# A change to a kernel

A Trainium2 kernel in Tile. Each change is traced through the code before it is run; then its result is given, and at the end why.

## The inputs

From the reference program:

~~~python
kernel_name = 'mk_cond_resid_d2_seqx_r4_64bf8c'
~~~

The reference program's inputs, by name, type and shape:

~~~text
x: float32 [16, 256, 512]
cond_2048: float32 [16, 512]
L0_cond_W_emb: float32 [512, 1024]
L0_cond_b_emb: float32 [1024]
L0_cond_g_norm: float32 [512]
L0_cond_W_qkv: float32 [512, 1536]
L0_cond_g_q: float32 [32]
L0_cond_g_k: float32 [32]
L0_cond_W_out: float32 [512, 512]
L1_cond_W_ih: float32 [512, 1536]
L1_cond_W_hh: float32 [512, 1536]
L1_cond_b_ih: float32 [1536]
L1_cond_b_hh: float32 [1536]
~~~

## The kernel

This version passes the check below.

~~~python
from contextlib import ExitStack
import concourse.bass as bass
import concourse.tile as tile
from concourse import mybir
from concourse.masks import make_identity
from concourse._compat import with_exitstack
F32 = mybir.dt.float32
AF = mybir.ActivationFunctionType
ALU = mybir.AluOpType
AX = mybir.AxisListType
PSUM = bass.MemoryType.PSUM
P = 128
EPS = 1e-6
@with_exitstack
def kernel_body(
    ctx: ExitStack,
    tc: tile.TileContext,
    x: bass.AP,
    cond: bass.AP,
    w_emb: bass.AP,
    b_emb: bass.AP,
    g_norm: bass.AP,
    w_qkv: bass.AP,
    g_q: bass.AP,
    g_k: bass.AP,
    w_out: bass.AP,
    w_ih: bass.AP,
    w_hh: bass.AP,
    b_ih: bass.AP,
    b_hh: bass.AP,
    out: bass.AP,
):
    nc = tc.nc
    B, T, D = x.shape
    H = 16
    DH = D // H
    KC = D // P
    NT = T // P
    HG = P // DH
    NG = H // HG
    assert (B, T, D, KC, NT, HG, NG) == (16, 256, 512, 4, 2, 4, 4)
    const = ctx.enter_context(tc.tile_pool(name="const", bufs=1))
    wpool = ctx.enter_context(tc.tile_pool(name="weights", bufs=1))
    ident = const.tile([P, P], F32, name="ident")
    make_identity(nc, ident)
    eps = const.tile([P, 1], F32, name="eps")
    nc.vector.memset(eps, EPS)
    oT = const.tile([P, KC, T, B], F32, name="oT")
    wo = const.tile([P, KC, D], F32, name="wo")
    xin = ctx.enter_context(tc.tile_pool(name="xin", bufs=4))
    ada_a = const.tile([P, KC, B], F32, name="ada_a")
    ada_s = const.tile([P, KC, B], F32, name="ada_s")
    gq_col = const.tile([P, 1], F32, name="gq_col")
    gk_col = const.tile([P, 1], F32, name="gk_col")
    b_rows = const.tile([P, 4, P], F32, name="b_rows")
    cond_sb = const.tile([KC * B, P], F32, name="cond_sb")
    for k in range(KC):
        (nc.scalar, nc.sync)[k % 2].dma_start(
            cond_sb[k * B : (k + 1) * B, :], cond[:, k * P : (k + 1) * P]
        )
    h0T = const.tile([P, KC, B], F32, name="h0T")
    cols = const.tile([P, 38], F32, name="cols")
    work = ctx.enter_context(ExitStack())
    p1 = work.enter_context(tc.tile_pool(name="p1", bufs=1))
    p2 = work.enter_context(tc.tile_pool(name="p2", bufs=2))
    small = work.enter_context(tc.tile_pool(name="small", bufs=4))
    ps_lg = ctx.enter_context(tc.tile_pool(name="ps_lg", bufs=1, space=PSUM))
    ps = ctx.enter_context(tc.tile_pool(name="ps", bufs=1, space=PSUM))
    rows = p1.tile([12, P], F32, tag="qkn", name="rows", bufs=4)
    nc.scalar.dma_start(rows[0:8, :], b_emb.rearrange("(m c) -> m c", c=P))
    nc.scalar.dma_start(rows[8:12, :], g_norm.rearrange("(m c) -> m c", c=P))
    rows_b = p1.tile([26, P], F32, tag="qkn", name="rows_b", bufs=4)
    for r, g in ((0, g_q), (1, g_k)):
        nc.scalar.dma_start(
            rows_b[r : r + 1, :].rearrange("o (i d) -> o i d", d=DH),
            g.rearrange("(o i d) -> o i d", o=1, i=1).to_broadcast([1, HG, DH]),
        )
    nc.scalar.dma_start(rows_b[2:14, :], b_ih.rearrange("(m c) -> m c", c=P))
    nc.scalar.dma_start(rows_b[14:26, :], b_hh.rearrange("(m c) -> m c", c=P))
    x_tiles = {}
    def load_x(b):
        xt = p2.tile([P, NT, D], F32, tag="x", name=f"x_{b}")
        nc.sync.dma_start(xt, x[b].rearrange("(n p) d -> p n d", p=P))
        x_tiles[b] = xt
    load_x(0)
    we = wpool.tile([P, KC, 2 * D], F32, tag="w_a", name="we")
    wq = wpool.tile([P, KC, 3 * D], F32, tag="w_b", name="wq")
    for i in range(2):
        for k in range(KC):
            c = slice(i * (D // 2), (i + 1) * (D // 2))
            nc.sync.dma_start(
                we[:, k, :].rearrange("p (h c) -> p h c", h=2)[:, :, c],
                w_emb[k * P : (k + 1) * P, :].rearrange("p (h c) -> p h c", h=2)[:, :, c],
            )
        for k in range(2 * i, 2 * i + 2):
            nc.sync.dma_start(wq[:, k, 0 : 2 * D], w_qkv[k * P : (k + 1) * P, 0 : 2 * D])
    load_x(1)
    for k in range(KC):
        nc.sync.dma_start(wq[:, k, 2 * D :], w_qkv[k * P : (k + 1) * P, 2 * D :])
    qT = p1.tile([P, NG, T], F32, name="qT")
    kT = p1.tile([P, NG, T], F32, name="kT")
    def tile_ps(name, bank, shape=(P, D)):
        pool = ps if len(bank) == 1 else ps_lg
        return pool.tile(list(shape), F32, tag=bank, name=name)
    class Rsqrt:
        def __init__(self, ss, n, w, name):
            self.ss, self.n, self.w, self.name = ss, n, w, name
        def tile(self, tag):
            return small.tile([P, self.w], F32, tag=f"{tag}{self.w}", name=f"{tag}_{self.name}")
        def first(self):
            self.m = self.tile("m")
            nc.vector.tensor_scalar(self.m, self.ss, 1.0 / self.n, EPS, ALU.mult, ALU.add)
            self.y0 = self.tile("y0")
            nc.scalar.activation(self.y0, self.ss, AF.Ln, bias=eps, scale=1.0 / self.n)
            nc.scalar.activation(self.y0, self.y0, AF.Exp, scale=-0.5)
        def second(self):
            u = self.tile("u")
            nc.vector.scalar_tensor_tensor(u, self.y0, -0.5, self.y0, ALU.mult, ALU.mult)
            nc.vector.tensor_tensor(u, u, self.m, ALU.mult)
            y = self.tile("y")
            nc.vector.scalar_tensor_tensor(y, u, 1.5, self.y0, ALU.add, ALU.mult)
            return y
    class Batch:
        pass
    batches = [Batch() for _ in range(B)]
    def norm_first(b, parts=range(NT)):
        if parts[0] == 0:
            batches[b].xs = p1.tile([P, NT, D], F32, tag="xs", name=f"xs_{b}")
            batches[b].ssx = small.tile([P, NT], F32, tag="ssx", name=f"ssx_{b}")
            batches[b].rs = Rsqrt(batches[b].ssx, D, NT, f"x{b}")
        for n in parts:
            nc.scalar.activation(
                batches[b].xs[:, n, :], x_tiles[b][:, n, :], AF.Square,
                accum_out=batches[b].ssx[:, n : n + 1],
            )
    def norm_apply(b, rstd):
        for n in range(NT):
            nc.vector.tensor_scalar(
                batches[b].xs[:, n, :], x_tiles[b][:, n, :], rstd[:, n : n + 1],
                None, ALU.mult,
            )
        batches[b].xnT = p1.tile([P, KC, T], F32, tag="xnT", name=f"xnT_{b}", bufs=2)
        if 0 < b and b + 2 < B:
            load_x(b + 2)
    R, QR = 2, P // 2
    def turn_block(dst, src):
        for r in range(R):
            q = slice(QR * r, QR * r + QR)
            nc.tensor.transpose(dst[r], src[q], ident[q, q])
    def turn_x(b, banks):
        tps = [tile_ps(f"tpx_{b}_{r}", banks[r], (P, KC, NT, QR)) for r in range(R)]
        for c in range(KC):
            for n in range(NT):
                turn_block(
                    [tp[:, c, n, :] for tp in tps], batches[b].xs[:, n, c * P : (c + 1) * P]
                )
        return tps
    def put_x(b, r, tps, chunks=range(KC), engine=nc.vector):
        for c in chunks:
            a, s = ada_a[:, c, b : b + 1], ada_s[:, c, b : b + 1]
            dst = batches[b].xnT[:, c, :].rearrange("p (n r q) -> p n r q", n=NT, r=R)[:, :, r]
            if engine is nc.scalar:
                nc.scalar.activation(dst, tps[r][:, c], AF.Identity, bias=s, scale=a)
            else:
                nc.vector.tensor_scalar(dst, tps[r][:, c], a, s, ALU.mult, ALU.add)
    def project(b, n, s, ks, a):
        if isinstance(a, str):
            a = tile_ps(f"qkv_{b}_{n}_{s}", a)
        for k in ks:
            for j in range(4):
                nc.tensor.matmul(
                    a[32 * j : 32 * j + 32, :],
                    batches[b].xnT[:, k, n * P + 32 * j : n * P + 32 * j + 32],
                    wq[:, k, s * D : (s + 1) * D],
                    start=(k == 0),
                    stop=(k == KC - 1),
                )
        return a
    def square(b, n, s, a):
        sq = p1.tile([P, D], F32, tag="sq", name=f"sq_{b}_{n}_{s}")
        nc.scalar.activation(sq, a, AF.Square)
        return sq
    def sum_heads(ss, s, sq):
        nc.vector.tensor_reduce(ss[:, s, :], sq.rearrange("p (h d) -> p h d", d=DH), AX.X, ALU.add)
    def put_v(b, n, a):
        if n == 0:
            batches[b].v = p2.tile([P, NT, D], F32, tag="v", name=f"v_{b}")
        nc.scalar.copy(batches[b].v[:, n, :], a)
    def norm_qk(b, n, accs, rstd):
        out = []
        for s in range(2):
            qk = p1.tile([P, H, DH], F32, tag="qkn", name=f"qkn_{b}_{n}_{s}", bufs=4)
            nc.vector.tensor_tensor(
                qk,
                accs[s].rearrange("p (h d) -> p h d", d=DH),
                rstd[:, s * H : (s + 1) * H].unsqueeze(2).to_broadcast([P, H, DH]),
                ALU.mult,
            )
            out.append(qk.rearrange("p h d -> p (h d)"))
        return out
    def turn_qk(b, n, normed, banks):
        tps = [tile_ps(f"tpqk_{b}_{n}_{r}", banks[r], (P, 2, NG, QR)) for r in range(R)]
        for s in range(2):
            for c in range(NG):
                turn_block([tp[:, s, c, :] for tp in tps], normed[s][:, c * P : (c + 1) * P])
        return tps
    def put_qk(n, r, tps, engine):
        for s, (dst, g) in enumerate(((qT, gq_col), (kT, gk_col))):
            dst = dst[:, :, n * P + QR * r : n * P + QR * r + QR]
            if engine is nc.scalar:
                nc.scalar.activation(dst, tps[r][:, s], AF.Copy, scale=g)
            else:
                nc.vector.tensor_scalar(dst, tps[r][:, s], g, None, ALU.mult)
    class Group:
        pass
    def logits(b, g):
        w = Group()
        w.b, w.g = b, g
        w.lg = [
            ps_lg.tile([P, NT, T], F32, tag=f"lg{i}", name=f"lg_{b}_{g}_{i}") for i in range(HG)
        ]
        for n in range(NT):
            for i in range(HG):
                r = slice(i * DH, (i + 1) * DH)
                nc.tensor.matmul(
                    w.lg[i][:, n, :],
                    qT[r, g, n * P : (n + 1) * P],
                    kT[r, g, :],
                    start=True,
                    stop=True,
                )
        w.turned = []
        w.neg = small.tile([P, HG, NT], F32, tag="neg", name=f"neg_{b}_{g}")
        w.den = small.tile([P, HG, NT], F32, tag="den", name=f"den_{b}_{g}")
        w.rden = small.tile([P, HG, NT], F32, tag="rden", name=f"rden_{b}_{g}")
        w.attn = [None] * HG
        return w
    def maxima(w, heads):
        for i in heads:
            nc.vector.tensor_reduce(w.neg[:, i, :], w.lg[i], AX.X, ALU.max, negate=True)
    def exps(w, heads):
        for i in heads:
            a = p1.tile([P, NT, T], F32, tag="attn", name=f"attn_{w.b}_{w.g}_{i}", bufs=8)
            for n in range(NT):
                nc.scalar.activation(
                    a[:, n, :], w.lg[i][:, n, :], AF.Exp,
                    bias=w.neg[:, i, n : n + 1], accum_out=w.den[:, i, n : n + 1],
                )
            w.attn[i] = a
    def normalize(w, heads=range(HG), engine=nc.gpsimd):
        r = slice(heads[0], heads[-1] + 1)
        nc.vector.reciprocal(w.rden[:, r, :], w.den[:, r, :])
        for i in heads:
            for n in range(NT):
                engine.tensor_scalar(
                    w.attn[i][:, n, :], w.attn[i][:, n, :], w.rden[:, i, n : n + 1], 1.0,
                    ALU.mult, ALU.mult,
                )
    def turn_pair(w, pair, banks):
        if pair == 0:
            w.attnT = p1.tile([P, HG, NT, T], F32, tag="attnT", name=f"attnT_{w.b}_{w.g}")
        tps = [tile_ps(f"tpa_{w.b}_{w.g}_{pair}_{r}", banks[r], (P, R, NT, NT, QR)) for r in range(R)]
        for i in range(R):
            for n in range(NT):
                for k in range(NT):
                    turn_block(
                        [tp[:, i, k, n, :] for tp in tps],
                        w.attn[R * pair + i][:, n, k * P : (k + 1) * P],
                    )
        w.turned += tps
    def turn(w, banks=("lg0", "lg1", "lg2", "lg3")):
        if w is None:
            return
        for pair in range(HG // R):
            turn_pair(w, pair, banks[R * pair : R * pair + R])
    def put_turned_bank(w, i, engine):
        h, r = i // R * R, i % R
        dst = w.attnT[:, h : h + R].rearrange("p h k (n r c) -> p h k n r c", n=NT, r=R)[:, :, :, :, r]
        (nc.scalar.copy if engine is nc.scalar else nc.vector.tensor_copy)(dst, w.turned[i])
    def put_turned(w, engines):
        if w is None:
            return
        for i, e in enumerate(engines):
            put_turned_bank(w, i, nc.scalar if e == "a" else nc.vector)
    def weigh(w, bank):
        if w is None:
            return
        v = batches[w.b].v
        w.o = tile_ps(f"o_{w.b}_{w.g}", bank, (P, T))
        for k in range(NT):
            for i in range(HG):
                h = w.g * HG + i
                nc.tensor.matmul(
                    w.o[i * DH : (i + 1) * DH, :],
                    v[:, k, h * DH : (h + 1) * DH],
                    w.attnT[:, i, k, :],
                    start=(k == 0),
                    stop=(k == NT - 1),
                )
    def put_weighed(w, engine=nc.scalar):
        if w is None:
            return
        (nc.scalar.copy if engine is nc.scalar else nc.vector.tensor_copy)(oT[:, w.g, :, w.b], w.o)
    class Stats:
        def __init__(self, b, n):
            self.b, self.n = b, n
            self.ss = small.tile([P, 2, H], F32, tag="ssqk", name=f"ssqk_{b}_{n}")
            self.rs = Rsqrt(self.ss.rearrange("p s h -> p (s h)"), DH, 2 * H, f"qk{b}_{n}")
        def square(self, s, a):
            return square(self.b, self.n, s, a)
        def add(self, s, sq):
            sum_heads(self.ss, s, sq)
    def slot0(b, w, prev, st):
        m = b + 1
        if b == 0:
            project(b, 1, 2, range(1, KC), st.v1)
            maxima(w, range(HG))
            exps(w, range(HG))
            norm_apply(2, batches[2].rs.second())
            put_v(b, 1, st.v1)
            st.q = project(m, 0, 0, range(KC), "A")
            tpx = turn_x(2, "YZ")
            for r in range(R):
                put_x(2, r, tpx)
            st.s0 = Stats(m, 0)
            st.s0.add(0, st.s0.square(0, st.q))
            st.k = project(m, 0, 1, (0, 1), "X")
            normalize(w)
            return
        put_v(b, 1, st.v1)
        st.q = project(m, 0, 0, range(KC), "A")
        tpx = turn_x(b + 2, "YZ") if b + 2 < B else None
        maxima(w, range(HG))
        exps(w, range(HG))
        st.s0 = Stats(m, 0)
        sq = st.s0.square(0, st.q)
        turn(prev)
        if tpx:
            put_x(b + 2, 0, tpx)
        put_turned(prev, "vava")
        st.k = project(m, 0, 1, (0, 1), "X")
        if tpx:
            put_x(b + 2, 1, tpx)
        st.s0.add(0, sq)
        normalize(w)
        weigh(prev, "Y")
        put_weighed(prev)
    def slot1(b, w, prev, st):
        m = b + 1
        project(m, 0, 1, (2, 3), st.k)
        st.q1 = project(m, 1, 0, (0, 1, 2), "Z")
        maxima(w, range(HG))
        exps(w, range(HG))
        sq = st.s0.square(1, st.k)
        turn(prev)
        put_turned(prev, "vava")
        project(m, 1, 0, (3,), st.q1)
        st.s0.add(1, sq)
        if b + 3 < B:
            norm_first(b + 3, (0,))
        st.s0.rs.first()
        st.s1 = Stats(m, 1)
        st.sq = st.s1.square(0, st.q1)
        weigh(prev, "Y")
        put_weighed(prev)
        st.rstd = st.s0.rs.second()
        normalize(w)
    def slot2(b, w, prev, st):
        m = b + 1
        k = project(m, 1, 1, range(KC), "Y")
        maxima(w, range(HG))
        st.qk0 = norm_qk(m, 0, (st.q, st.k), st.rstd)
        st.v0 = project(m, 0, 2, (0,), "A")
        exps(w, range(HG))
        st.s1.add(0, st.sq)
        sq = st.s1.square(1, k)
        turn(prev)
        put_turned(prev, "vava")
        project(m, 0, 2, (1,), st.v0)
        st.s1.add(1, sq)
        if b + 3 < B:
            norm_first(b + 3, (1,))
        st.s1.rs.first()
        if b + 3 < B:
            batches[b + 3].rs.first()
        weigh(prev, "X")
        put_weighed(prev)
        if b == 0:
            for c in range(KC):
                d = wo[:, c, c * P : (c + 1) * P]
                nc.vector.tensor_tensor(d, d, ident, ALU.add)
        elif b <= 4:
            i = b - 1
            wide = small.tile([P, KC, 32], F32, tag="wide", name=f"wide_{i}", bufs=1)
            c0 = (0, 4, 8, 20)[i]
            nc.vector.tensor_copy(
                wide, cols[:, 14 + c0 : 18 + c0].unsqueeze(2).to_broadcast([P, KC, 32])
            )
            nc.vector.transpose(b_rows[:, i, :], wide.rearrange("p q b -> p (q b)"))
        st.accs = (st.q1, k)
        st.rstd = st.s1.rs.second()
        normalize(w)
    def slot3(b, w, prev, st):
        m = b + 1
        project(m, 0, 2, (2, 3), st.v0)
        st.v1 = project(m, 1, 2, (0, 1), "X")
        maxima(w, range(HG))
        qk1 = norm_qk(m, 1, st.accs, st.rstd)
        tq0 = turn_qk(m, 0, st.qk0, "ZY")
        if b + 3 < B:
            rstd = batches[b + 3].rs.second()
        exps(w, range(HG))
        put_qk(0, 0, tq0, nc.vector)
        put_qk(0, 1, tq0, nc.scalar)
        put_v(m, 0, st.v0)
        turn(prev)
        put_turned(prev, "vava")
        tq1 = turn_qk(m, 1, qk1, "ZY")
        project(m, 1, 2, (2, 3), st.v1)
        put_qk(1, 0, tq1, nc.vector)
        put_qk(1, 1, tq1, nc.scalar)
        if b + 3 < B:
            norm_apply(b + 3, rstd)
        normalize(w)
        weigh(prev, "A")
        put_weighed(prev)
        if m == B - 1:
            put_v(m, 1, st.v1)
    TI = 16
    first = []
    def project_first(k):
        if k == 0:
            first.extend(tile_ps(f"first_{i}", f"lg{i}", (P, 2, TI * B)) for i in range(KC // 2))
        for m in range(KC):
            for j in range(4):
                nc.tensor.matmul(
                    first[m // 2][32 * j : 32 * j + 32, m % 2, :],
                    wo[:, k, m * P + 32 * j : m * P + 32 * j + 32],
                    oT[:, k, 0:TI, :].rearrange("p t b -> p (t b)"),
                    start=(k == 0 and m % 2 == 0),
                    stop=(k == KC - 1),
                    skip_group_check=True,
                )
    def last_batch(prev):
        b, before = B - 1, None
        w = logits(b, 0)
        for g in range(NG):
            if before:
                weigh(before, "Z")
            turn_pair(prev, 0, "AX")
            maxima(w, (0, 1))
            exps(w, (0, 1))
            if before:
                put_weighed(before, nc.vector)
            turn_pair(prev, 1, "YZ")
            maxima(w, (2, 3))
            exps(w, (2, 3))
            put_turned_bank(prev, 0, nc.vector)
            normalize(w, (0, 1))
            put_turned_bank(prev, 2, nc.vector)
            put_turned_bank(prev, 1, nc.scalar)
            put_turned_bank(prev, 3, nc.scalar)
            if g < NG - 1:
                normalize(w, (2, 3))
                before, prev, w = prev, w, logits(b, g + 1)
        project_first(0)
        project_first(1)
        normalize(w, (2,), nc.vector)
        normalize(w, (3,))
        turn_pair(w, 0, ("lg2", "lg3"))
        turn_pair(w, 1, "AX")
        weigh(prev, "Z")
        put_turned(w, "vava")
        put_weighed(prev)
        weigh(w, "Y")
        put_weighed(w, nc.vector)
        project_first(2)
        project_first(3)
    E = mybir.EngineType
    E = mybir.EngineType
    ORDERED = {E.PE, E.DVE, E.Activation, E.Pool}
    with tc.manual_schedule(engines=ORDERED):
        nc.scalar.preload_act_table_set("natural_log_exp_and_others")
        st = Batch()
        pe = tile_ps("ps_emb", "Z", (P, 2, P))
        nc.vector.memset(pe, 0.0)
        tp = tile_ps("tp_h0", "lg2", (P, KC, B))
        nc.tensor.transpose(
            tp.rearrange("p k b -> p (k b)"), cond_sb, ident[: KC * B, : KC * B]
        )
        nc.vector.tensor_copy(h0T, tp)
        tp = tile_ps("tp_rows", "lg3")
        nc.tensor.transpose(tp[:, :12], rows, ident[:12, :12])
        nc.vector.tensor_copy(cols[:, :12], tp[:, :12])
        b_cols = cols[:, 0:8].rearrange("p (h m) -> p h m", h=2)
        norm_first(0)
        batches[0].rs.first()
        norm_apply(0, batches[0].rs.second())
        def embed(i):
            for k in range(KC):
                for j in range(4):
                    nc.tensor.matmul(
                        pe[32 * j : 32 * j + B, i, :],
                        h0T[:, k, :],
                        we[:, k, :].rearrange("p (h m j c) -> p j h m c", h=2, j=4, c=32)[
                            :, j, :, 2 * i : 2 * i + 2
                        ],
                        start=(k == 0),
                        stop=(k == KC - 1),
                    )
            emb = small.tile([P, 2, 2, 32], F32, tag="emb", name=f"emb_{i}", bufs=1)
            m = slice(2 * i, 2 * i + 2)
            nc.vector.transpose(emb.rearrange("p h m b -> p (h m b)"), pe[:, i, :])
            bias = [b_cols[:, h, m].unsqueeze(2).to_broadcast([P, 2, B]) for h in range(2)]
            nc.vector.tensor_tensor(emb[:, 0, :, 0:B], emb[:, 0, :, 0:B], bias[0], ALU.add)
            nc.vector.scalar_tensor_tensor(
                ada_a[:, m], emb[:, 0, :, 0:B], 1.0,
                cols[:, 8 + 2 * i : 10 + 2 * i].unsqueeze(2).to_broadcast([P, 2, B]),
                ALU.add, ALU.mult,
            )
            nc.vector.tensor_tensor(ada_s[:, m], emb[:, 1, :, 0:B], bias[1], ALU.add)
        def put_x0(c):
            put_x(0, 0, tpx, (c,))
            put_x(0, 1, tpx, (c,), nc.scalar)
        def q_and_k(k, halves=range(NT)):
            for n in halves:
                for i in range(2):
                    accs[n][i] = project(0, n, i, (k,), accs[n][i])
        tpx = turn_x(0, ("lg0", "lg1"))
        embed(0)
        put_x0(0)
        put_x0(1)
        accs = [["A", "X"], ["lg2", "lg3"]]
        q_and_k(0)
        q_and_k(1, (0,))
        embed(1)
        q_and_k(1, (1,))
        put_x0(2)
        put_x0(3)
        q_and_k(2)
        q_and_k(3)
        load_x(2)
        nc.sync.dma_start(wo, w_out.rearrange("(k p) n -> p k n", p=P))
        wih = wpool.tile([P, KC, 3 * D], F32, tag="w_a", name="wih")
        for k in range(KC):
            nc.sync.dma_start(wih[:, k, :], w_ih[k * P : (k + 1) * P, :])
        v = project(0, 0, 2, range(KC), "Y")
        s0, s1 = Stats(0, 0), Stats(0, 1)
        s0.add(0, s0.square(0, accs[0][0]))
        s0.add(1, s0.square(1, accs[0][1]))
        s0.rs.first()
        s1.add(0, s1.square(0, accs[1][0]))
        rstd = s0.rs.second()
        s1.add(1, s1.square(1, accs[1][1]))
        s1.rs.first()
        qk = norm_qk(0, 0, accs[0], rstd)
        rstd = s1.rs.second()
        norm_first(1)
        batches[1].rs.first()
        tp = tile_ps("tp_rows_b", "lg0")
        nc.tensor.transpose(tp[:, :26], rows_b, ident[:26, :26])
        tq = turn_qk(0, 0, qk, "AX")
        st.v1 = project(0, 1, 2, (0,), "Z")
        qk = norm_qk(0, 1, accs[1], rstd)
        nc.vector.tensor_copy(cols[:, 12:], tp[:, :26])
        bcols = cols[:, 14:38]
        nc.vector.tensor_tensor(bcols[:, 0:8], bcols[:, 0:8], bcols[:, 12:20], ALU.add)
        nc.vector.tensor_scalar(gq_col, cols[:, 12:13], DH ** -0.5, None, ALU.mult)
        nc.vector.tensor_copy(gk_col, cols[:, 13:14])
        norm_apply(1, batches[1].rs.second())
        put_qk(0, 0, tq, nc.vector)
        put_qk(0, 1, tq, nc.scalar)
        put_v(0, 0, v)
        tq = turn_qk(0, 1, qk, ("lg2", "lg3"))
        tpx = turn_x(1, ("lg0", "lg1"))
        put_qk(1, 0, tq, nc.vector)
        put_qk(1, 1, tq, nc.scalar)
        put_x(1, 0, tpx)
        put_x(1, 1, tpx, engine=nc.scalar)
        norm_first(2)
        batches[2].rs.first()
        prev = None
        for b in range(B - 1):
            for g in range(NG):
                w = logits(b, g)
                (slot0, slot1, slot2, slot3)[g](b, w, prev, st)
                prev = w
        last_batch(prev)
    TG = P // B
    xins = {}
    def in_blocks(a, i, j, s):
        a = a[:, i * TG : (i + 1) * TG, :].rearrange("b (s i) (q j c) -> s j b i q c", s=2, j=4, c=32)
        return a[s, j]
    def load_block(i):
        if i < T // TG:
            xins[i] = xin.tile([P, TG // 2, KC, 32], F32, tag="xin", name=f"xin_{i}")
            for j in range(4):
                for s in range(2):
                    r = 32 * j + B * s
                    nc.sync.dma_start(xins[i][r : r + B], in_blocks(x, i, j, s))
    for i in range(4):
        load_block(i)
    whh = wpool.tile([P, KC, 3 * D], F32, tag="w_b", name="whh")
    for k in range(KC):
        nc.sync.dma_start(whh[:, k, :], w_hh[k * P : (k + 1) * P, :])
    work.close()
    gru = ctx.enter_context(tc.tile_pool(name="gru", bufs=2))
    R_, Z_, N_ = range(3)
    gates = [
        [tile_ps(f"g{name}_{i}", banks[i], (P, w, P)) for i in range(2)]
        for name, banks, w in (("r", ("A", "lg2"), 1), ("z", ("X", "lg3"), 1), ("n", "ZY", 2))
    ]
    NI = T // TI
    xTs = {}
    acc = {}
    def product(acc, w, m, k, rhs):
        for j in range(4):
            nc.tensor.matmul(
                acc[32 * j : 32 * j + 32, :],
                w[:, k, m * P + 32 * j : m * P + 32 * j + 32],
                rhs,
                start=(k == 0),
                stop=(k == KC - 1),
            )
    def put_block(i):
        grp, half = divmod(i, TI // TG)
        if half == 0:
            xTs[grp] = gru.tile([P, KC, TI, B], F32, tag="xT", name=f"xT_{grp}", bufs=3)
        nc.vector.transpose(
            xTs[grp][:, :, half * TG : (half + 1) * TG, :].rearrange("p q (s i) b -> p i q s b", s=2),
            xins[i],
        )
        load_block(i + 4)
    def output_step(grp, i):
        m, k = divmod(i, KC)
        if k == 0:
            acc["o"] = tile_ps(f"o_{grp}_{m}", ("lg0", "lg1")[m % 2], (P, TI * B))
        product(
            acc["o"], wo, m, k,
            oT[:, k, grp * TI : (grp + 1) * TI, :].rearrange("p t b -> p (t b)"),
        )
    def put_output(grp, m, o=None):
        a = xTs[grp][:, m].rearrange("p t b -> p (t b)")
        nc.vector.tensor_tensor(a, o or acc["o"], a, ALU.add)
    def open_gate(p, g):
        for i in range(gates[g][p].shape[1]):
            for j in range(4):
                nc.tensor.matmul(
                    gates[g][p][32 * j : 32 * j + 32, i, :],
                    ident[:, 32 * j : 32 * j + 32],
                    b_rows[:, g + i, :],
                    start=(i == 0),
                    stop=True,
                    skip_group_check=True,
                )
    def seed(p):
        nc.scalar.copy(gates[R_][p % 2][:, 0, :], b_rows[:, 0, :])
        nc.scalar.copy(gates[N_][p % 2], b_rows[:, 2:4, :])
        nc.scalar.copy(gates[Z_][p % 2][:, 0, :], b_rows[:, 1, :])
    def gate_part(dst, rows, w, g, k, stationary):
        for j in range(4):
            nc.tensor.matmul(
                dst[32 * j : 32 * j + rows, :],
                stationary,
                w[:, k, g * D : (g + 1) * D].rearrange("p (q j c) -> p j q c", q=KC, c=32)[:, j],
                start=False,
                stop=True,
                skip_group_check=True,
            )
    def input_part(p, g, k):
        grp, ti = divmod(2 * p, TI)
        x2 = xTs[grp][:, k, ti : ti + 2, :].rearrange("p t b -> p (t b)")
        gate_part(gates[g][p % 2][:, 0, :], 32, wih, g, k, x2)
    def state_part(t, g, hT):
        dst = gates[g][t // 2 % 2]
        for k in range(KC):
            gate_part(dst[:, dst.shape[1] - 1, :], hT.shape[2], whh, g, k, hT[:, k, :])
    def turned(name, t, gate):
        tr = gru.tile([P, KC, 2, B], F32, tag=f"tr{name}", name=f"tr{name}_{t}")
        nc.vector.transpose(tr.rearrange("p q s b -> p (q s b)"), gate)
        return tr
    done = None
    def store(i, y):
        osb = gru.tile([P, TG // 2, KC, 32], F32, tag="osb", name=f"osb_{i}")
        nc.vector.transpose(osb, y.rearrange("p q (s i b) -> p i q s b", s=2, b=B))
        for j in range(4):
            for s in range(2):
                r = 32 * j + B * s
                nc.sync.dma_start(in_blocks(out, i, j, s), osb[r : r + B])
    def store_last(y, tl, n):
        tp = tile_ps(f"tpy_{tl}", ("lg1", "lg0")[n == 1], (P, KC, P))
        for q in range(KC):
            nc.tensor.transpose(
                tp[0 : n * B, q, :], y[:, q, tl * B : (tl + n) * B], ident
            )
        ol = gru.tile([P, KC, P], F32, tag="osb", name=f"ol_{tl}")
        t0 = T - TG + tl
        dst = out[:, t0 : t0 + n, :].rearrange("b t (q c) -> t b q c", c=P)
        if n > 1:
            nc.scalar.copy(ol[0 : n * B], tp[0 : n * B])
            nc.sync.dma_start(dst, ol[0 : n * B])
            return
        for i, (copy, queue) in enumerate(
            ((nc.vector.tensor_copy, nc.sync), (nc.scalar.copy, nc.scalar))
        ):
            q = slice(2 * i, 2 * i + 2)
            copy(ol[0:B, q], tp[0:B, q])
            queue.dma_start(dst[0, :, q], ol[0:B, q])
    with tc.manual_schedule(engines=ORDERED):
        padded = []
        for i in range(2):
            padded.append(gru.tile([P, KC, 2 * B], F32, name=f"padded_{i}", bufs=1))
            nc.gpsimd.memset(padded[i], 0.0)
        for i in range(TI // TG):
            put_block(i)
        for c in (slice(0, 2 * B), slice(2 * B, TI * B)):
            for i, o in enumerate(first):
                a = xTs[0][:, 2 * i : 2 * i + 2].rearrange("p q t b -> p q (t b)")[:, :, c]
                nc.vector.tensor_tensor(a, o[:, :, c], a, ALU.add)
        for g in (R_, N_, Z_):
            open_gate(0, g)
            state_part(0, g, h0T)
            for k in range(KC):
                input_part(0, g, k)
        parts = [(g, k) for g in (R_, N_, Z_) for k in range(KC)]
        hT = h0T
        for t in range(T):
            tl = t % TG
            p, s = divmod(t, 2)
            grp, ti = divmod(t, TI)
            if tl == 0:
                y = gru.tile([P, KC, P], F32, tag="y", name=f"y_{t}", bufs=3)
            more = 2 * p + 2 < T
            if s == 0 and p > 0 and more:
                seed(p + 1)
            gr, gz, gn = (gates[g][p % 2] for g in range(3))
            if s == 0:
                ni = turned("i", t, gn[:, 0, :])
            if t > 0:
                for g in (R_, N_, Z_):
                    state_part(t, g, padded[p % 2] if s else hT)
            def tile_of(name):
                return gru.tile([P, KC, B], F32, tag=name, name=f"{name}_{t}")
            r = tile_of("r")
            nc.scalar.activation(r, turned("r", t, gr[:, 0, :])[:, :, s, :], AF.Sigmoid)
            n = tile_of("n")
            nc.vector.tensor_tensor(n, turned("h", t, gn[:, 1, :])[:, :, s, :], r, ALU.mult)
            nc.vector.tensor_tensor(n, n, ni[:, :, s, :], ALU.add)
            nc.scalar.activation(n, n, AF.Tanh)
            z = tile_of("z")
            nc.scalar.activation(z, turned("z", t, gz[:, 0, :])[:, :, s, :], AF.Sigmoid)
            if t == 0:
                for g in (R_, N_, Z_):
                    open_gate(1, g)
            ready = []
            for u in range(t + 2 if t else 0, t + 3):
                if u // TI + 1 < NI:
                    output_step(u // TI + 1, u % TI)
                    if u % KC == KC - 1:
                        ready.append((u // TI + 1, u % TI // KC, acc["o"]))
            if more:
                for g, k in parts[6 * s : 6 * s + 6]:
                    input_part(p + 1, g, k)
            if t == T - 1:
                store_last(y, 0, TG - 1)
            if s == 0:
                h = padded[p % 2][:, :, B:]
            else:
                h = gru.tile([P, KC, B], F32, tag="h", name=f"h_{t}", bufs=4)
            nc.vector.tensor_tensor(h, hT, n, ALU.subtract)
            nc.vector.tensor_tensor(h, h, z, ALU.mult)
            nc.vector.tensor_tensor(h, h, n, ALU.add)
            hT = h
            (nc.gpsimd if t + 1 < T else nc.vector).tensor_tensor(
                y[:, :, tl * B : (tl + 1) * B], xTs[grp][:, :, ti, :], h, ALU.add
            )
            if t < TI // TG:
                put_block(TI // TG + t)
            for done_step in ready:
                put_output(*done_step)
            block = t // TG + 2 * TI // TG
            if tl == TG - 2 and block < T // TG:
                put_block(block)
            if tl == 4 and done is not None:
                store(*done)
                done = None
            if tl == TG - 1:
                done = (t // TG, y)
        store_last(y, TG - 1, 1)
_INS = [
    "x", "cond_2048", "L0_cond_W_emb", "L0_cond_b_emb", "L0_cond_g_norm", "L0_cond_W_qkv",
    "L0_cond_g_q", "L0_cond_g_k", "L0_cond_W_out", "L1_cond_W_ih", "L1_cond_W_hh",
    "L1_cond_b_ih", "L1_cond_b_hh",
]
_OUTS = [((16, 256, 512), "float32")]
def kernel(**inputs):
    import numpy as _np
    import concourse.bacc as _bacc
    import concourse.tile as _tile
    from concourse import mybir as _mybir
    from concourse.bass_utils import run_bass_kernel_spmd as _run
    nc = _bacc.Bacc("TRN2", target_bir_lowering=False, num_devices=1)
    arrays, args = {}, []
    for name in _INS:
        a = _np.ascontiguousarray(inputs[name])
        arrays[f"in_{name}_dram"] = a
        args.append(nc.dram_tensor(f"in_{name}_dram", a.shape, _mybir.dt.from_np(a.dtype), kind="ExternalInput").ap())
    for i, (shape, dtype) in enumerate(_OUTS):
        dt = _mybir.dt.from_np(_np.dtype(dtype))
        args.append(nc.dram_tensor(f"out_{i}_dram", shape, dt, kind="ExternalOutput").ap())
    with _tile.TileContext(nc) as tc:
        kernel_body(tc, *args)
    r = _run(nc, [arrays], core_ids=[0])
    got = tuple(r.results[0][f"out_{i}_dram"] for i in range(len(_OUTS)))
    return got[0]
~~~

## The check

Each version is built for the chip and then run in the instruction-level simulator with its race detector on. The run must end, and the outputs must be finite and agree with the reference within bounds. A version can fail by a data race, a semaphore race, a deadlock, NaN or inf, wrong values, a read of memory that it has not written, or a refusal by the build. The simulator fills memory that was never written with NaN and refuses most reads of bytes that still belong to an earlier tile. Tile gives a tile its slot at its first write; tiles of one tag take their slots in the order in which the code first writes them, while other ready work may be reordered; a deadlock over slots is found when the kernel is built. The race detector takes semaphore waits and drains, with what follows from them, as order. Queue order serves between TensorE's matmuls and transposes, except in the row-tile case below; on another engine it does not order a compute instruction's write after an earlier compute instruction's read, whatever the distance. It also counts as data races, when nothing orders them, two engines on one PSUM bank and 32-partition quadrant, reads included; two matmuls from different row tiles of one tiling mode into one bank and quadrant; and two Pool instructions in which different Q7 cores both read or both write the same 16 partitions, the cores being counted from each operand's start partition. A wait on an engine's compute instruction covers its earlier compute instructions. Most reads of SBUF or PSUM bytes last written under another tensor's name are refused, padding included.

## Change 1, to the kernel above

~~~diff
--- before.py
+++ after.py
@@ -548,15 +548,17 @@
         s0, s1 = Stats(0, 0), Stats(0, 1)
         s0.add(0, s0.square(0, accs[0][0]))
         s0.add(1, s0.square(1, accs[0][1]))
+        norm_first(1, (0,))
         s0.rs.first()
         s1.add(0, s1.square(0, accs[1][0]))
         rstd = s0.rs.second()
         s1.add(1, s1.square(1, accs[1][1]))
+        norm_first(1, (1,))
         s1.rs.first()
+        batches[1].rs.first()
         qk = norm_qk(0, 0, accs[0], rstd)
         rstd = s1.rs.second()
-        norm_first(1)
-        batches[1].rs.first()
+        norm_first(2, (0,))
         tp = tile_ps("tp_rows_b", "lg0")
         nc.tensor.transpose(tp[:, :26], rows_b, ident[:26, :26])
         tq = turn_qk(0, 0, qk, "AX")
@@ -567,18 +569,18 @@
         nc.vector.tensor_tensor(bcols[:, 0:8], bcols[:, 0:8], bcols[:, 12:20], ALU.add)
         nc.vector.tensor_scalar(gq_col, cols[:, 12:13], DH ** -0.5, None, ALU.mult)
         nc.vector.tensor_copy(gk_col, cols[:, 13:14])
-        norm_apply(1, batches[1].rs.second())
         put_qk(0, 0, tq, nc.vector)
         put_qk(0, 1, tq, nc.scalar)
-        put_v(0, 0, v)
+        norm_first(2, (1,))
+        batches[2].rs.first()
+        norm_apply(1, batches[1].rs.second())
         tq = turn_qk(0, 1, qk, ("lg2", "lg3"))
         tpx = turn_x(1, ("lg0", "lg1"))
         put_qk(1, 0, tq, nc.vector)
         put_qk(1, 1, tq, nc.scalar)
         put_x(1, 0, tpx)
         put_x(1, 1, tpx, engine=nc.scalar)
-        norm_first(2)
-        batches[2].rs.first()
+        put_v(0, 0, v)
         prev = None
         for b in range(B - 1):
             for g in range(NG):
~~~

### Trace

1. The hunks in order.
   - `norm_first(1)` is split. Part 0 goes after `s0.add(1, ...)` and part 1 after `s1.add(1, ...)`. `batches[1].rs.first()` goes right after `s1.rs.first()`. Touches `xs_1`, `ssx_1` and tags `m2`, `y02`.
   - `norm_first(2, (0,))` is added before `tp_rows_b`. Touches `xs_2` (pool `p1`, tag `xs`, bufs 1) and `ssx_2`.
   - `norm_apply(1, ...)` moves from before `put_qk(0, 0, ...)` to after `batches[2].rs.first()`.
   - `norm_first(2, (1,))` and `batches[2].rs.first()` move up to just before it.
   - `put_v(0, 0, v)` moves after `put_x(1, 1, ...)`. It reads bank Y and first-writes `v_0`.

2. Early `norm_first(1, (0,))`: can `xs_1` take its slot there? The tag `xs` has one slot, held by `xs_0`. The accesses of `xs_0` are the Square writes, `norm_apply(0, ...)` and `turn_x(0, ("lg0", "lg1"))`, all written earlier in the code. The transposes need only `xs_0`, `ident` and free banks, so the slot comes free. `x_1` comes from `load_x(1)`, issued earlier. This step closes.

3. `batches[1].rs.first()` reads `ssx_1`. Column 0 is written by `norm_first(1, (0,))` and column 1 by `norm_first(1, (1,))`, both placed before it. The tags `m2` and `y02` have four slots each, and only batches 0, 1 and 2 use them so far. No trouble there.

4. `norm_first(2, (0,))`: `parts[0] == 0`, so it makes `xs_2` and issues an ACT Square into `xs_2[:, 0, :]`. That is the tile's first write, so it needs the single `xs` slot, held by `xs_1`. Which accesses of `xs_1` remain? `norm_apply(1, ...)` writes `batches[1].xs[:, n, :]` on DVE, and `turn_x(1, ("lg0", "lg1"))` reads it on PE. Both come later in the code. The slot is released only after all accessors of `xs_1`, so the ACT Square must wait for `turn_x(1, ...)`.

5. Is that wait alone fatal? ACT is in `ORDERED`, so its later work stands behind it: `put_qk(0, 1, tq, nc.scalar)`, `norm_first(2, (1,))` and the Ln/Exp of `batches[2].rs.first()`. PE needs for `turn_x(1, ...)`: bank lg0, free after the DVE copy of `tp[:, :26]`; bank lg1, free after the earlier ACT `put_x0` reads; and `xs_1` scaled by `norm_apply(1, ...)`. The PE work before it uses A and X (after `norm_qk(0, 0, ...)`), Z, and lg2/lg3 (after `norm_qk(0, 1, ...)`). None of this needs ACT work behind the blocked Square. What matters is whether DVE can reach `norm_apply(1, ...)`.

6. DVE order after `norm_qk(0, 1, ...)`: the `cols` copy, the bias add, `gq_col`, `gk_col`, `put_qk(0, 0, tq, nc.vector)`, then from `batches[2].rs.first()` the line `nc.vector.tensor_scalar(self.m, self.ss, 1.0 / self.n, EPS, ...)`, and only then `batches[1].rs.second()` and `norm_apply(1, ...)`. The `self.ss` there is `ssx_2`, both columns, written as `accum_out` by the ACT Squares of `norm_first(2, (0,))` and `norm_first(2, (1,))`.

7. The circle is complete: DVE's `m` for batch 2 waits for the ACT Squares into `xs_2`. The first Square waits for `xs_1` to be released. That release waits for `turn_x(1, ...)` on PE, which waits for `norm_apply(1, ...)` on DVE. That stands behind the `m` instruction in the fixed DVE order. Could reordering escape it? `with tc.manual_schedule(engines=ORDERED)` includes `E.DVE` and `E.Activation`, so the written order holds. `bufs` for `xs` is 1 in `p1 = ... bufs=1`, with no override in `norm_first`.

8. The remaining move is `put_v(0, 0, v)`. Bank Y is next wanted by `turn_x(2, "YZ")` in `slot0`, later in the code. `v_0` is first written by this copy, then by `put_v(b, 1, st.v1)`, and first read in `weigh`. Harmless.

9. Weighing: steps 4 to 7 give one certain cycle on every schedule, over the single `xs` slot. It is met when slots are handed out in the build, before any data could be wrong. The forecast is a deadlock.

Verdict before the run: it deadlocks (chance of passing: 3 in 100).

### Result

The version deadlocked.

~~~text
DeadlockException: Deadlock detected!
Tile xs_2_368 (needed by I-370, InstActivation from kernel.py::132) is waiting for a slot of tag 'xs' of pool 'p1' (bufs=1); all of that tag's slots are held by xs_1_329.
Tile x_3_422 (needed by I-423, InstDMACopy from kernel.py::83) is waiting for a slot of tag 'x' of pool 'p2' (bufs=2); all of that tag's slots are held by x_1_124, x_2_296.
Tile whh_9917 (needed by I-9918, InstDMACopy from kernel.py::607) is waiting for a slot of tag 'w_b' of pool 'weights' (bufs=1); all of that tag's slots are held by wq_111.
Tile xin_4_9942 (needed by I-9943, InstDMACopy from kernel.py::602) is waiting for a slot of tag 'xin' of pool 'xin' (bufs=4); all of that tag's slots are held by xin_0_9881, xin_1_9890, xin_2_9899, xin_3_9908.
If the tiles on a line above must be live at the same time, raise bufs= for their tag or give some of them another tag.
  line 813, in kernel: with _tile.TileContext(nc) as tc:
~~~

## Trying a fix

Steps 4 to 7 found it: xs_2_368, wanted by I-370, is the Square of `norm_first(2, (0,))`; xs_1_329 holds the only xs slot. The x_3, whh and xin_4 lines are followers. Squares need a scratch output outside `xs`; `sq` supplies it without more SBUF.

~~~diff
--- before.py
+++ after.py
@@ -126,13 +126,14 @@
     def norm_first(b, parts=range(NT)):
         if parts[0] == 0:
-            batches[b].xs = p1.tile([P, NT, D], F32, tag="xs", name=f"xs_{b}")
             batches[b].ssx = small.tile([P, NT], F32, tag="ssx", name=f"ssx_{b}")
             batches[b].rs = Rsqrt(batches[b].ssx, D, NT, f"x{b}")
         for n in parts:
+            xsq = p1.tile([P, D], F32, tag="sq", name=f"xsq_{b}_{n}")
             nc.scalar.activation(
-                batches[b].xs[:, n, :], x_tiles[b][:, n, :], AF.Square,
+                xsq, x_tiles[b][:, n, :], AF.Square,
                 accum_out=batches[b].ssx[:, n : n + 1],
             )
     def norm_apply(b, rstd):
+        batches[b].xs = p1.tile([P, NT, D], F32, tag="xs", name=f"xs_{b}")
         for n in range(NT):
             nc.vector.tensor_scalar(
~~~

The elementwise squares are never read, so only `accum_out` matters, and `xs_2` is now first written by `norm_apply(2, ...)`, after `turn_x(1, ...)`. The risk moves to the single `sq` slot: at every `norm_first`, the preceding `sq` tile already has its `sum_heads` read written earlier, so no circle forms. Scratch is 2048 bytes, the size `sq` already has, so the space total stands. A fault hidden by the first deadlock remains possible but looks unlikely. Chance of passing: 91 in 100.

The patched version passed the check.

The run confirms that the xs circle was the only fault the check meets here; the patched version was not run on a chip. The patch cures the fault and keeps every move of the change. It adds a possible wait: the norm Squares now share the single `sq` slot with the q and k squares, so a Square can wait for the `sum_heads` read before it. The try's sentence on that read is too wide: at `norm_first(2, (0,))`, for one, the preceding `sq` tile is `xsq_1_1`, which nothing reads. Its only access is its own Square, earlier on ACT, so no circle forms there either. No other printed place needs mending.

## Why change 1 failed

A tile gets its slot at its first write, and only once every access of the tile that holds the slot is done. Under `manual_schedule(engines=ORDERED)` such an access must not stand behind work that waits for that write. Before the change, `norm_first(2)` and `batches[2].rs.first()` stood after `norm_apply(1, ...)` and `turn_x(1, ...)`, and that order protected these lines.

On a chip. The build stops while the instructions are being ordered, so no program exists and nothing reaches a chip.

The trace in hindsight. The forecast was right, and steps 4 to 7 decided it. Step 3 is loose in "only batches 0, 1 and 2 use them so far", which holds for the code before the batch loop as a whole but not at that line: the tags are built from the width, `f"{tag}{self.w}"`, so m2 and y02 serve only the `x` norms, in the end those of all 16 batches, and at that line only batches 0 and 1 have used them, as batch 2's `first()` comes later. The conclusion there stands. The patched version passes with `put_v(0, 0, v)` in its new place, which settles step 8 for the simulator.

To carry over. When a tile's first write is moved earlier under a fixed engine order, check that every access of the tile holding its slot can still run without anything that waits for that write, whether for its data or by standing behind it in an engine's order.
